# A change to a kernel

A Trainium2 kernel in raw Bass. Each change is traced through the code before it is run; then its result is given, and at the end why.

## The kernel

This version passes the check below. Parts that the changes do not touch are left out, as marked.

~~~python
from contextlib import ExitStack
import numpy as np
import concourse.bass as bass
from concourse import mybir
P = 128
F32 = mybir.dt.float32
I32 = mybir.dt.int32
U32 = mybir.dt.uint32
ALU = mybir.AluOpType
ACT = mybir.ActivationFunctionType
AX = mybir.AxisListType.X
LN_EPS = 1e-5
NORM_EPS = 1e-12
TOPW_EPS = 1e-8
LEVELS = 7
BLOCK = 32
OUTER = LEVELS - 1
INNER = 5
def shape_constants(sequences):
    ident = np.eye(P, dtype=np.float32)
    s = np.arange(P)[:, None] % BLOCK
    t = np.arange(BLOCK)[None, :]
    owned = [s == t] + [((s >> (l + 1)) == (t >> (l + 1))) & ((s >> l) % 2 == 0) & ((t >> l) % 2 == 1)
                        for l in range(INNER)]
    owned = np.stack([np.tile(m, (1, sequences)) for m in owned], axis=1).astype(np.float32)
    experts = np.broadcast_to(np.arange(8, dtype=np.float32), (P, 8)).copy()
    return ident, owned, experts
def decoder_kernel(nc, x, ctx, ctxT, wq, wk, wv, wg, wo, xwT, gateT, downT, down_b, up, up_b,
                   ident_c, owned_c, experts_c, out):
    B, T, D = x.shape
    H = wq.shape[1] // P
    KC = D // P
    GB = 4
    NG = B // GB
    N = GB * T
    E = gateT.shape[1]
    EJ = downT.shape[1] // P
    assert T == P and D == 256 and N == 512 and E == 8
    with ExitStack() as stack:
        def sb(name, shape, dt=F32):
            return stack.enter_context(nc.sbuf_tensor(name, shape, dt))
        def bank(name):
            return stack.enter_context(nc.psum_tensor(name, [P, 512], F32))
        def sem(name):
            return stack.enter_context(nc.semaphore(name))
        wq_sb, wk_sb, wv_sb, wg_sb = (sb(n, [P, KC, H * P]) for n in ("wq_sb", "wk_sb", "wv_sb", "wg_sb"))
        wo_sb = sb("wo_sb", [P, H, D])
        xw_sb = sb("xw_sb", [P, KC, D])
# ... lines 49 to 54 left out
        N_IN = GB * BLOCK
# ... lines 56 to 62 left out
        x_res = sb("x_res", [P, GB, D])
        ctx_sb = sb("ctx_sb", [P, GB, D])
        ctxT_sb = sb("ctxT_sb", [P, KC, GB, T])
# ... lines 66 to 81 left out
        attnT = sb("attnT", [P, GB, T])
        o_sb = sb("o_sb", [P, GB, P])
        oT_sb = sb("oT_sb", [P, H, N])
        x_mid = sb("x_mid", [P, GB, D])
# ... lines 86 to 108 left out
        bank_q, bank_k, bank_gv, bank_lo, bank_hi, bank_o, tail0, tail1 = (
            bank(n) for n in ("bank_q", "bank_k", "bank_gv", "bank_lo", "bank_hi", "bank_o", "tail0", "tail1"))
        tails = (tail0, tail1)
        w_in, c_in, x_in, ctx_in, out_free = (sem(n) for n in ("w_in", "c_in", "x_in", "ctx_in", "out_free"))
        consts_set = sem("consts_set")
        g_mm, q_mm, k_mm, v_mm, norm_mm, level_mm, o_mm, oT_mm = (
            sem(n) for n in ("g_mm", "q_mm", "k_mm", "v_mm", "norm_mm", "level_mm", "o_mm", "oT_mm"))
        tail_mm = (sem("tail_mm0"), sem("tail_mm1"))
        tail_free = (sem("tail_free0"), sem("tail_free1"))
        alpha_set, q_set, k_set, oT_set, attnT_set = (
            sem(n) for n in ("alpha_set", "q_set", "k_set", "oT_set", "attnT_set"))
# ... lines 120 to 122 left out
        ln_stat, ln_var, ln_out = sem("ln_stat"), sem("ln_var"), sem("ln_out")
        ln_rstd, rnorm_set, x_res_set = sem("ln_rstd"), sem("rnorm_set"), sem("x_res_set")
        row_stat, max_set, pooled_set, gate_max_set, logits_set, small, weighted = (
            sem(n) for n in ("row_stat", "max_set", "pooled_set", "gate_max_set", "logits_set", "small", "weighted"))
        (WO0, WO1, PROJ0, PROJ1, XT0, XT1, X2T0, X2T1, SCORES, PT, AV0, AV1, X3T0, X3T1,
         GATE, H0, H1, H2, H3, WT, UP0, UP1) = range(22)
        def fills(i, f):
            if isinstance(i, int) and i == 0:
                return 0
            return 11 * i - 10 + f // 2 - (1 if isinstance(i, int) and i == NG and f > XT1 else 0)
        def norms_done(i, k):
            if isinstance(i, int) and i == 0:
                return 0
            return 3 * i - 2 + k - (1 if isinstance(i, int) and i == NG else 0)
        def positive(engine, s, value):
            if not isinstance(value, int) or value > 0:
                engine.wait_ge(s, value)
        def view(tensor, start, dims):
            whole = tensor[:]
            return bass.AP(whole.tensor, whole.offset + start, [list(whole.ap[0])] + dims)
        N_W, N_C = 16 * 11, 16 * 3
        block = stack.enter_context(nc.Block())
        @block.sync
        def _(sp):
            def load_x(i):
                sp.dma_start(x_next[:], x[bass.ts(i, GB)].rearrange("b t d -> t b d")).then_inc(x_in, 16)
            def load_ctx(i):
                for c in range(KC):
                    sp.dma_start(ctxT_sb[:, c], ctxT[bass.ts(i, GB), P * c:P * c + P].rearrange("b p t -> p b t")
                                 ).then_inc(ctx_in, 16)
            def load_ctx2(i):
                sp.dma_start(ctx_sb[:], ctx[bass.ts(i, GB)].rearrange("b t d -> t b d")).then_inc(ctx_in, 16)
            load_x(0)
            for dst, src in ((ident, ident_c), (owned, owned_c), (experts, experts_c)):
                sp.dma_start(dst[:], src).then_inc(c_in, 16)
            for dst, src in ((wg_sb, wg), (wq_sb, wq), (wk_sb, wk), (wv_sb, wv)):
                sp.dma_start(dst[:], src.rearrange("(c p) n -> p c n", p=P)).then_inc(w_in, 16)
            load_ctx(0)
            load_ctx2(0)
            sp.dma_start(wo_sb[:], wo.rearrange("(h p) n -> p h n", p=P)).then_inc(w_in, 16)
            for dst, src in ((xw_sb, xwT), (gate_sb, gateT), (down_sb, downT)):
                sp.dma_start(dst[:], src.rearrange("(c p) n -> p c n", p=P)).then_inc(w_in, 16)
            sp.dma_start(downb_sb[:], down_b).then_inc(w_in, 16)
            sp.dma_start(up_sb[:], up.rearrange("(j p) n -> p j n", p=P)).then_inc(w_in, 16)
            sp.dma_start(upb_sb[:], up_b).then_inc(w_in, 16)
            sp.wait_ge(ln_out, 1)
            sp.wait_ge(x_res_set, 1)
            load_x(1)
            def store(i):
                for f in (UP0, UP1):
                    sp.wait_ge(tail_free[f % 2], fills(i, f) + 1)
                sp.dma_start(out[bass.ts(i - 1, GB)].rearrange("b t d -> t b d"), out_sb[:]).then_inc(out_free, 16)
            def body(i, last):
                sp.wait_ge(tail_mm[1], fills(i, PROJ1) + 1)
                load_ctx(i)
                if not last:
                    sp.wait_ge(x_res_set, i + 1)
                    sp.wait_ge(ln_out, norms_done(i, 0) + 1)
                    load_x(i + 1)
                sp.wait_ge(tail_mm[1], fills(i, AV1) + 1)
                load_ctx2(i)
                store(i)
# ... lines 185 to 187 left out
            store(NG)
            sp.wait_ge(out_free, 16 * (NG + 1))
        @block.gpsimd
        def _(pool):
            nc.gpsimd.memset(neg_half[:], -0.5)
            nc.gpsimd.memset(ones[:], 1.0)
            nc.gpsimd.memset(out_sb[:], 0.0).then_inc(out_free, 16)
            nc.gpsimd.memset(attnT[:], 0.0).then_inc(consts_set, 1)
            pool.wait_ge(consts_set, 1)
            def ln_power(i, k):
                pool.wait_ge(ln_var, norms_done(i, k) + 1)
                positive(pool, ln_out, norms_done(i, k))
                nc.gpsimd.tensor_tensor(rstd[:], var_eps[:], neg_half[:, 0:GB], ALU.pow).then_inc(ln_rstd, 1)
            def keep_x(i):
                pool.wait_ge(x_in, 16 * (i + 1))
                if not (isinstance(i, int) and i == 0):
                    for f in (WO0, WO1):
                        pool.wait_ge(tail_free[f], fills(i, f) + 1)
                nc.gpsimd.tensor_tensor(pool_scratch[:], neg_half[:, 0:1], neg_half[:, 0:1], ALU.mult)
                nc.gpsimd.tensor_copy(x_res[:], x_next[:]).then_inc(x_res_set, 1)
            def reciprocal_norms(n, par):
                pool.wait_ge(norm_sq_set, n + 1)
                if not (isinstance(n, int) and n < 2):
                    pool.wait_ge(v_set, n - 1)
                    pool.wait_ge(o_set, n - 1)
                nc.gpsimd.tensor_tensor(rnorm[:, par].rearrange("p a b -> p (a b)"),
                                        norm_sq[:].rearrange("p a b -> p (a b)"), neg_half[:],
                                        ALU.pow).then_inc(rnorm_set, 1)
            def body(i, tail):
                ln_power(i, 0)
                keep_x(i)
                if tail:
                    ln_power(i, 1)
                reciprocal_norms(i * H, 0)
                for h in range(H):
                    if tail and h == 4:
                        ln_power(i, 2)
                    if h < H - 1:
                        reciprocal_norms(i * H + h + 1, (h + 1) % 2)
# ... lines 227 to 232 left out
        def _(act):
            def head_in(n, par):
                act.wait_ge(g_mm, n + 1)
                if not (isinstance(n, int) and n < 2):
                    act.wait_ge(level_mm, LEVELS * (n - 1))
                nc.scalar.activation(alpha[:, par], bank_gv[:], ACT.Sigmoid).then_inc(alpha_set, 1)
                act.wait_ge(q_mm, n + 1)
                positive(act, norm_mm, n)
                nc.scalar.copy(q_raw[:, par], bank_q[:])
                nc.scalar.activation(squares[:, 0], bank_q[:], ACT.Square).then_inc(q_set, 1)
                act.wait_ge(k_mm, n + 1)
                nc.scalar.copy(qk_dec[:, par, 1], bank_k[:])
                nc.scalar.activation(squares[:, 1], bank_k[:], ACT.Square).then_inc(k_set, 1)
            def oT_out(n, h):
                act.wait_ge(oT_mm, n + 1)
                nc.scalar.copy(oT_sb[:, h], bank_o[:]).then_inc(oT_set, 1)
            def expand(n):
                positive(act, o_mm, n)
                act.wait_ge(level_mm, LEVELS * (n + 1))
                outer = bank_o[:].rearrange("p (b t) -> p b t", b=GB)
                for r in range(3):
                    lo, t0 = BLOCK * r, BLOCK * (r + 1) if r != 1 else 2 * BLOCK
                    nc.scalar.copy(attnT[lo:lo + BLOCK, :, t0:T], outer[lo:lo + BLOCK, :, t0:T])
                act.wait_ge(blocks_set, n + 1)
                for r in range(T // BLOCK):
                    lo = BLOCK * r
                    last = nc.scalar.copy(attnT[lo:lo + BLOCK, :, lo:lo + BLOCK], blocks[lo:lo + BLOCK])
                last.then_inc(attnT_set, 1)
            def pre(i, heads, tail):
                if tail:
                    for f in (PROJ0, PROJ1):
                        act.wait_ge(tail_mm[f % 2], fills(i, f) + 1)
                        nc.scalar.copy(projT[:, f % 2].rearrange("p b t -> p (b t)"),
                                       tails[f % 2][:]).then_inc(tail_free[f % 2], 1)
                if heads:
                    for f in (XT0, XT1):
                        act.wait_ge(tail_mm[f % 2], fills(i, f) + 1)
                        nc.scalar.copy(xnT[:, f % 2], tails[f % 2][:]).then_inc(tail_free[f % 2], 1)
            def gelu(i, f):
                j = f - H0
                act.wait_ge(tail_mm[f % 2], fills(i, f) + 1)
                nc.scalar.activation(hidden[:, j], tails[f % 2][:], ACT.Gelu,
                                     bias=downb_sb[:, j:j + 1]).then_inc(tail_free[f % 2], 1)
            def tail_piece(i, s):
                if s == 1 or s == 5:
                    for f in (X2T0, X2T1) if s == 1 else (X3T0, X3T1):
                        act.wait_ge(tail_mm[f % 2], fills(i, f) + 1)
                        nc.scalar.copy(xnT2[:, f % 2], tails[f % 2][:]).then_inc(tail_free[f % 2], 1)
                if s == 2:
                    act.wait_ge(max_set, i)
                    for b in range(GB):
                        last = nc.scalar.activation(probs[:, b], tail0[:, T * b:T * b + T], ACT.Exp,
                                                    bias=neg_max[:, b:b + 1], accum_out=prob_sum[:, b:b + 1])
                    last.then_inc(tail_free[0], 1)
                if s == 3:
                    act.wait_ge(tail_mm[1], fills(i, PT) + 1)
                    nc.scalar.copy(probsT[:].rearrange("p b t -> p (b t)"), tail1[:]).then_inc(tail_free[1], 1)
                if s == 6:
                    act.wait_ge(logits_set, i)
                    nc.scalar.activation(gate_exp[:], logits[:], ACT.Exp).then_inc(gate_exp_set, 1)
                    gelu(i, H0)
                if s == 7:
                    gelu(i, H3)
            def late_piece(i, s):
                if s == 6:
                    gelu(i, H1)
                    gelu(i, H2)
            def body(i, tail):
                pre(i, True, tail)
                head_in(i * H, 0)
                for h in range(H):
                    n = i * H + h
                    if h < H - 1:
                        head_in(n + 1, (h + 1) % 2)
                    if h > 0:
                        oT_out(n - 1, h - 1)
                    if tail:
                        tail_piece(i, h)
                    expand(n)
                    if tail:
                        late_piece(i, h)
                oT_out(i * H + H - 1, H - 1)
            act.wait_ge(consts_set, 1)
            body(0, False)
            act.wait_ge(w_in, N_W)
            with act.Fori(1, NG) as i:
                body(i, True)
            pre(NG, False, True)
            for s in range(H):
                tail_piece(NG, s)
                late_piece(NG, s)
        @block.vector
        def _(dve):
            def wait_first(s, value):
                dve.wait_ge(s, value)
                nc.vector.memset(scratch[:], 0.0)
            def layernorm(i, k, src):
                base = norms_done(i, k)
                for b in range(GB):
                    last = nc.vector.bn_stats(stats[:, b], src[:, b])
                last.then_inc(ln_stat, 1)
                wait_first(ln_stat, 2 * base + 1)
                for b in range(GB):
                    last = nc.vector.bn_aggr(mean_var[:, b], stats[:, b])
                last.then_inc(ln_stat, 1)
                dve.wait_ge(ln_stat, 2 * base + 2)
                nc.vector.tensor_scalar(var_eps[:], mean_var[:, :, 1], LN_EPS, None, ALU.add).then_inc(ln_var, 1)
                dve.wait_ge(ln_rstd, base + 1)
                if k == 1 and not (isinstance(i, int) and i == NG):
                    dve.wait_ge(tail_mm[1], fills(i, XT1) + 1)
                elif k == 2:
                    dve.wait_ge(tail_mm[1], fills(i, X2T1) + 1)
                for b in range(GB):
                    last = nc.vector.tensor_scalar(xn[:, b], src[:, b], mean_var[:, b, 0:1], rstd[:, b:b + 1],
                                                   ALU.subtract, ALU.mult)
                last.then_inc(ln_out, 1)
            def q_decayed(n, par):
                dve.wait_ge(q_set, n + 1)
                dve.wait_ge(alpha_set, n + 1)
                if not (isinstance(n, int) and n < 2):
                    dve.wait_ge(level_mm, LEVELS * (n - 1))
                nc.vector.tensor_tensor(qk_dec[:, par, 0], q_raw[:, par], alpha[:, par], ALU.mult).then_inc(level0_set, 1)
            def decay(n, par, l):
                w = 2 ** (l - 1)
                m = N // (2 * w)
                src = spans if l > 1 else alpha
                off = (0 if l > 1 else par * N) + (0 if l < 3 else 2 * (N // 2 - N // 2 ** (l - 1)))
                pair = view(qk_dec, par * 2 * N + w, [[N - w, 2], [2 * w, m], [1, w]])
                other = view(src, off, [[1, 2], [2, m], [0, w]])
                dve.wait_ge(level_mm, LEVELS * n + l)
                dve.wait_ge(k_set, n + 1) if l == 1 else dve.wait_ge(span_set, 5 * n + l - 1)
                dve.wait_ge(level0_set, n + 1) if l == 1 else dve.wait_ge(decayed, OUTER * n + l - 1)
                nc.vector.tensor_tensor(pair, pair, other, ALU.mult).then_inc(decayed, 1)
                if l < LEVELS - 1:
                    to = 2 * (N // 2 - N // 2 ** l)
                    nc.vector.tensor_tensor(spans[:, to:to + m], view(src, off, [[2, m]]),
                                            view(src, off + 1, [[2, m]]), ALU.mult).then_inc(span_set, 1)
            def mask(n, half):
                slots = slice(0, 4) if half == 0 else slice(4, 6)
                of_bank = (bank_lo, bank_hi)[half][:, 0:(4 if half == 0 else 2) * N_IN]
                dve.wait_ge(level_mm, LEVELS * n + (3 if half == 0 else 5))
                nc.vector.tensor_tensor(by_level[:, slots].rearrange("p l b t -> p l (b t)"),
                                        of_bank.rearrange("p (l m) -> p l m", m=N_IN),
                                        owned[:, slots], ALU.mult).then_inc(masked, 1)
                if half == 1:
                    dve.wait_ge(masked, 2 * n + 2)
                    positive(dve, attnT_set, n)
                    nc.vector.tensor_reduce(blocks[:].rearrange("p b t -> p (b t)"),
                                            by_level[:].rearrange("p l b t -> p (b t) l"), AX,
                                            ALU.add).then_inc(blocks_set, 1)
            def squares_in(n):
                dve.wait_ge(norm_mm, n + 1)
                positive(dve, rnorm_set, n)
                nc.vector.tensor_scalar(norm_sq[:].rearrange("p a b -> p (a b)"), bank_k[:, 0:2 * GB],
                                        NORM_EPS * NORM_EPS, None, ALU.max).then_inc(norm_sq_set, 1)
            def v_scaled(n, par):
                dve.wait_ge(v_mm, n + 1)
                dve.wait_ge(rnorm_set, n + 1)
                if not (isinstance(n, int) and n < 2):
                    dve.wait_ge(o_mm, n - 1)
                nc.vector.tensor_tensor(v_sb[:, par], bank_gv[:].rearrange("p (b v) -> p b v", b=GB),
                                        rnorm[:, par, 1].unsqueeze(2).broadcast_to([P, GB, P]),
                                        ALU.mult).then_inc(v_set, 1)
            def o_scaled(n, par):
                dve.wait_ge(o_mm, n + 1)
                positive(dve, oT_mm, n)
                nc.vector.tensor_tensor(o_sb[:], bank_o[:].rearrange("p (b v) -> p b v", b=GB),
                                        rnorm[:, par, 0].unsqueeze(2).broadcast_to([P, GB, P]),
                                        ALU.mult).then_inc(o_set, 1)
            SMALL = 11
# ... lines 403 to 435 left out
            def tail_piece(i, s):
                if s == 0:
                    dve.wait_ge(x_res_set, i)
                    for f in (WO0, WO1):
                        dve.wait_ge(tail_mm[f], fills(i, f) + 1)
                        nc.vector.tensor_tensor(x_mid[:, 2 * f:2 * f + 2],
                                                tails[f][:].rearrange("p (b d) -> p b d", b=2),
                                                x_res[:, 2 * f:2 * f + 2], ALU.add).then_inc(tail_free[f], 1)
                    for f in (WO0, WO1):
                        dve.wait_ge(tail_free[f], fills(i, f) + 1)
                    layernorm(i, 1, x_mid)
                if s == 2:
                    dve.wait_ge(tail_mm[0], fills(i, SCORES) + 1)
                    nc.vector.tensor_reduce(prob_rsum[:], tail0[:].rearrange("p (b t) -> p b t", b=GB), AX,
                                            ALU.max).then_inc(row_stat, 1)
                    dve.wait_ge(row_stat, 2 * (i - 1) + 1)
                    nc.vector.tensor_scalar(neg_max[:], prob_rsum[:], -1.0, None, ALU.mult).then_inc(max_set, 1)
                if s == 4:
                    dve.wait_ge(tail_free[0], fills(i, SCORES) + 1)
                    nc.vector.reciprocal(prob_rsum[:], prob_sum[:]).then_inc(row_stat, 1)
                    dve.wait_ge(row_stat, 2 * (i - 1) + 2)
                    for f in (AV0, AV1):
                        dve.wait_ge(tail_mm[f % 2], fills(i, f) + 1)
                        for m in range(2):
                            b = 2 * (f - AV0) + m
                            ins = nc.vector.scalar_tensor_tensor(
                                out=x_mid[:, b], in0=tails[f % 2][:, D * m:D * m + D], scalar=prob_rsum[:, b:b + 1],
                                in1=x_mid[:, b], op0=ALU.mult, op1=ALU.add)
                        ins.then_inc(tail_free[f % 2], 1)
                    for f in (AV0, AV1):
                        dve.wait_ge(tail_free[f % 2], fills(i, f) + 1)
                    layernorm(i, 2, x_mid)
                if s == 5:
# ... lines 469 to 480 left out
                if s == 7:
                    for j in range(EJ):
                        f = H0 + j
                        dve.wait_ge(tail_free[f % 2], fills(i, f) + 1)
                        ins = nc.vector.tensor_tensor(
                            hidden[:, j].rearrange("p (b t) -> p b t", b=GB),
# ... lines 487 to 489 left out
            def late_piece(i, s):
                if s == 6:
                    softmaxed_gate(i)
                if s == 7:
                    dve.wait_ge(tail_mm[1], fills(i, WT) + 1)
                    nc.vector.tensor_copy(weightT[:].rearrange("e b t -> e (b t)"), tail1[0:E, :]).then_inc(tail_free[1], 1)
                    dve.wait_ge(out_free, 16 * i)
                    for f in (UP0, UP1):
                        k = f - UP0
                        dve.wait_ge(tail_mm[k], fills(i, f) + 1)
                        nc.vector.tensor_tensor(out_sb[:, 2 * k:2 * k + 2],
                                                tails[k][:].rearrange("p (b d) -> p b d", b=2),
                                                x_mid[:, 2 * k:2 * k + 2], ALU.add).then_inc(tail_free[k], 1)
            def head_start(n, par):
                squares_in(n)
                v_scaled(n, par)
            def body(i, tail):
                dve.wait_ge(x_in, 16 * (i + 1))
                layernorm(i, 0, x_next)
                if tail:
                    tail_piece(i, 0)
                q_decayed(i * H, 0)
                head_start(i * H, 0)
                for h in range(H):
                    n, par = i * H + h, h % 2
                    decay(n, par, 1)
                    decay(n, par, 2)
                    if h > 0:
                        o_scaled(n - 1, 1 - par)
                    if tail and h > 0:
                        tail_piece(i, h)
                    decay(n, par, 3)
                    if h < H - 1:
                        q_decayed(n + 1, 1 - par)
                    decay(n, par, 4)
                    mask(n, 0)
                    decay(n, par, 5)
                    decay(n, par, 6)
                    mask(n, 1)
                    if h < H - 1:
                        head_start(n + 1, 1 - par)
                    if tail:
                        late_piece(i, h)
                o_scaled(i * H + H - 1, (H - 1) % 2)
            dve.wait_ge(c_in, N_C)
            body(0, False)
            with dve.Fori(1, NG) as i:
                body(i, True)
            for s in range(H):
                tail_piece(NG, s)
                late_piece(NG, s)
        @block.tensor
        def _(pe):
            mm = nc.tensor.matmul
            def project(w, dst, h):
                for c in range(KC):
                    last = mm(dst[:], w[:, c, P * h:P * h + P], xnT[:, c], start=(c == 0), stop=(c == KC - 1))
                return last
            def project_g(n, h):
                positive(pe, v_set, n)
                project(wg_sb, bank_gv, h).then_inc(g_mm, 1)
            def project_q(n, h):
                positive(pe, q_set, n)
                project(wq_sb, bank_q, h).then_inc(q_mm, 1)
            def project_k(n, h):
                positive(pe, norm_sq_set, n)
                project(wk_sb, bank_k, h).then_inc(k_mm, 1)
            def project_v(n, h):
                pe.wait_ge(alpha_set, n + 1)
                for b in range(GB):
                    for c in range(KC):
                        last = mm(bank_gv[:, P * b:P * b + P], xnT[:, c, T * b:T * b + T], wv_sb[:, c, P * h:P * h + P],
                                  start=(c == 0), stop=(c == KC - 1))
                last.then_inc(v_mm, 1)
            def norms(n):
                pe.wait_ge(q_set, n + 1)
                pe.wait_ge(k_set, n + 1)
                for a in range(2):
                    for b in range(GB):
                        last = mm(bank_k[:, GB * a + b:GB * a + b + 1], squares[:, a, T * b:T * b + T], ones[:, 0:1],
                                  start=True, stop=True)
                last.then_inc(norm_mm, 1)
            def block_products(dst, slot, left, right):
                for b in range(GB):
                    for r in range(T // BLOCK):
                        at = T * b + BLOCK * r
                        to = slot * GB * BLOCK + b * BLOCK
                        last = mm(dst[BLOCK * r:BLOCK * r + BLOCK, to:to + BLOCK], left[:, at:at + BLOCK],
                                  right[:, at:at + BLOCK], start=True, stop=True)
                return last
            def level(n, par, l):
                q, k = qk_dec[:, par, 0], qk_dec[:, par, 1]
                if l > 0:
                    pe.wait_ge(decayed, OUTER * n + l)
                if l == 0:
                    pe.wait_ge(level0_set, n + 1)
                    pe.wait_ge(k_set, n + 1)
                    pe.wait_ge(q_set, n + 1)
                    positive(pe, masked, 2 * n)
                    block_products(bank_lo, 0, k, q_raw[:, par])
                    last = block_products(bank_lo, 1, k, q)
                elif l < 3:
                    last = block_products(bank_lo, l + 1, k, q)
                elif l < INNER:
                    last = block_products(bank_hi, l - 3, k, q)
                else:
                    if l == INNER:
                        positive(pe, oT_set, n)
                    w = 2 ** l
                    for b in range(GB):
                        for s in range(0, T, 2 * w):
                            at = T * b + s
                            last = mm(bank_o[s:s + w, at + w:at + 2 * w], k[:, at:at + w], q[:, at + w:at + 2 * w],
                                      start=True, stop=True)
                last.then_inc(level_mm, 1)
            def attend(n, par):
                pe.wait_ge(attnT_set, n + 1)
                pe.wait_ge(v_set, n + 1)
                for b in range(GB):
                    last = mm(bank_o[:, P * b:P * b + P], attnT[:, b], v_sb[:, par, b], start=True, stop=True)
                last.then_inc(o_mm, 1)
            def attend_transposed(n):
                pe.wait_ge(o_set, n + 1)
                for b in range(GB):
                    last = nc.tensor.transpose(bank_o[:, P * b:P * b + P], o_sb[:, b], ident[:])
                last.then_inc(oT_mm, 1)
            def fill(i, f):
                positive(pe, tail_free[f % 2], fills(i, f))
                return tails[f % 2]
            def transposed(i, f0):
                for c in range(KC):
                    dst = fill(i, f0 + c)
                    for b in range(GB):
                        last = nc.tensor.transpose(dst[:, T * b:T * b + T], xn[:, b, P * c:P * c + P], ident[:])
                    last.then_inc(tail_mm[(f0 + c) % 2], 1)
            def pre(i, heads, tail):
                if tail:
                    pe.wait_ge(ctx_in, 16 * (KC + 1) * i)
                    pe.wait_ge(oT_set, H * i)
                    for f in (WO0, WO1):
                        dst = fill(i, f)
                        for m in range(2):
                            b = 2 * f + m
                            for h in range(H):
                                last = mm(dst[:, D * m:D * m + D], oT_sb[:, h, T * b:T * b + T], wo_sb[:, h],
                                          start=(h == 0), stop=(h == H - 1))
                        last.then_inc(tail_mm[f], 1)
                    for f in (PROJ0, PROJ1):
                        j = f - PROJ0
                        dst = fill(i, f)
                        for c in range(KC):
                            last = mm(dst[:], xw_sb[:, c, P * j:P * j + P], ctxT_sb[:, c].rearrange("p b t -> p (b t)"),
                                      start=(c == 0), stop=(c == KC - 1))
                        last.then_inc(tail_mm[j], 1)
                if heads:
                    pe.wait_ge(ln_out, norms_done(i, 0) + 1)
                    transposed(i, XT0)
                    pe.wait_ge(tail_free[1], fills(i, XT1) + 1)
                    pe.wait_ge(tail_free[0], fills(i, XT0) + 1)
            def tail_piece(i, s):
                if s == 0:
                    pe.wait_ge(ln_out, norms_done(i, 1) + 1)
                    transposed(i, X2T0)
                if s == 1:
                    pe.wait_ge(tail_free[0], fills(i, X2T0) + 1)
                    pe.wait_ge(tail_free[1], fills(i, X2T1) + 1)
                    dst = fill(i, SCORES)
                    for b in range(GB):
                        for c in range(KC):
                            last = mm(dst[:, T * b:T * b + T], xnT2[:, c, T * b:T * b + T], projT[:, c, b],
                                      start=(c == 0), stop=(c == KC - 1))
                    last.then_inc(tail_mm[0], 1)
                if s == 2:
                    pe.wait_ge(tail_free[0], fills(i, SCORES) + 1)
                    dst = fill(i, PT)
                    for b in range(GB):
                        last = nc.tensor.transpose(dst[:, T * b:T * b + T], probs[:, b], ident[:])
                    last.then_inc(tail_mm[1], 1)
                if s == 3:
                    pe.wait_ge(tail_free[1], fills(i, PT) + 1)
                    for f in (AV0, AV1):
                        dst = fill(i, f)
# ... lines 672 to 687 left out
                if s == 5 or s == 6:
                    for f in (H0,) if s == 5 else (H1, H2, H3):
                        j = f - H0
                        dst = fill(i, f)
                        for c in range(KC):
                            last = mm(dst[:], down_sb[:, c, P * j:P * j + P], xnT2[:, c], start=(c == 0),
                                      stop=(c == KC - 1))
                        last.then_inc(tail_mm[f % 2], 1)
                if s == 7:
                    pe.wait_ge(small, 11 * i)
                    dst = fill(i, WT)
                    for b in range(GB):
                        last = nc.tensor.transpose(dst[0:E, T * b:T * b + T], weight[:, b], ident[:])
                    last.then_inc(tail_mm[1], 1)
                    pe.wait_ge(weighted, i)
                    pe.wait_ge(tail_free[1], fills(i, WT) + 1)
                    for f in (UP0, UP1):
                        dst = fill(i, f)
                        for m in range(2):
# ... lines 707 to 709 left out
                                   start=(j == 0), stop=False)
                            last = mm(dst[:, D * m:D * m + D], weightT[:, b], upb_sb[:], start=False, stop=True)
                        last.then_inc(tail_mm[f % 2], 1)
            def body(i, tail):
                pre(i, True, tail)
                n = i * H
                project_g(n, 0)
                project_q(n, 0)
                project_k(n, 0)
                project_v(n, 0)
                norms(n)
                for h in range(H):
                    n, par, more = i * H + h, h % 2, h < H - 1
                    if more:
                        project_g(n + 1, h + 1)
                    level(n, par, 0)
                    if more:
                        project_q(n + 1, h + 1)
                    level(n, par, 1)
                    if h > 0:
                        attend(n - 1, 1 - par)
                    if more:
                        project_k(n + 1, h + 1)
                    level(n, par, 2)
                    if h > 0:
                        attend_transposed(n - 1)
                    level(n, par, 3)
                    if more:
                        project_v(n + 1, h + 1)
                    level(n, par, 4)
                    if more:
                        norms(n + 1)
                    level(n, par, 5)
                    level(n, par, 6)
                    if tail:
                        tail_piece(i, h)
                attend(n, par)
                attend_transposed(n)
            pe.wait_ge(c_in, N_C)
            pe.wait_ge(consts_set, 1)
            pe.wait_ge(w_in, N_W)
            body(0, False)
            with pe.Fori(1, NG) as i:
                body(i, True)
            pre(NG, False, True)
            for s in range(H):
                tail_piece(NG, s)
def kernel(x, ctx_1024, L0_attn_Wq, L0_attn_Wk, L0_attn_Wv, L0_attn_Wg, L0_attn_Wo, L0_xattn_W,
           L0_ffn_gate_w, L0_ffn_down_w, L0_ffn_down_b, L0_ffn_up_w, L0_ffn_up_b):
    import concourse.bacc as bacc
    from concourse.bass_utils import run_bass_kernel_spmd
    E, BN, D = L0_ffn_down_w.shape
    ident, owned, experts = shape_constants(4)
    arrays = {
        "x": x,
        "ctx": ctx_1024,
        "ctxT": np.transpose(ctx_1024, (0, 2, 1)),
        "wq": L0_attn_Wq, "wk": L0_attn_Wk, "wv": L0_attn_Wv, "wg": L0_attn_Wg, "wo": L0_attn_Wo,
        "xwT": np.transpose(L0_xattn_W),
        "gateT": np.transpose(L0_ffn_gate_w),
        "downT": np.transpose(np.reshape(L0_ffn_down_w, (E * BN, D))),
        "down_b": np.transpose(np.reshape(L0_ffn_down_b, (E * BN // P, P))),
        "up": np.reshape(np.transpose(L0_ffn_up_w, (0, 2, 1)), (E * BN, D)),
        "up_b": L0_ffn_up_b,
        "ident_c": ident, "owned_c": owned, "experts_c": experts,
    }
    arrays = {name + "_dram": np.ascontiguousarray(a) for name, a in arrays.items()}
    nc = bacc.Bacc("TRN2", target_bir_lowering=False, num_devices=1)
    args = [nc.dram_tensor(name, a.shape, mybir.dt.from_np(a.dtype), kind="ExternalInput").ap()
            for name, a in arrays.items()]
    out = nc.dram_tensor("out_dram", x.shape, F32, kind="ExternalOutput").ap()
    decoder_kernel(nc, *args, out)
    r = run_bass_kernel_spmd(nc, [arrays], core_ids=[0])
    return r.results[0]["out_dram"]
~~~

## The check

Each version is built for the chip and then run in the instruction-level simulator with its race detector on. The run must end, and the outputs must be finite and agree with the reference within bounds. A version can fail by a data race, a semaphore race, a deadlock, NaN or inf, wrong values, a read of memory that it has not written, or a refusal by the build. The simulator fills memory that was never written with NaN and refuses most reads of bytes that still belong to an earlier tile.

## Change 1, to the kernel above

~~~diff
--- before.py
+++ after.py
@@ -109,6 +109,7 @@
         bank_q, bank_k, bank_gv, bank_lo, bank_hi, bank_o, tail0, tail1 = (
             bank(n) for n in ("bank_q", "bank_k", "bank_gv", "bank_lo", "bank_hi", "bank_o", "tail0", "tail1"))
         tails = (tail0, tail1)
+        wg_in, wq_in, wk_in, wv_in = (sem(n) for n in ("wg_in", "wq_in", "wk_in", "wv_in"))
         w_in, c_in, x_in, ctx_in, out_free = (sem(n) for n in ("w_in", "c_in", "x_in", "ctx_in", "out_free"))
         consts_set = sem("consts_set")
         g_mm, q_mm, k_mm, v_mm, norm_mm, level_mm, o_mm, oT_mm = (
@@ -124,7 +125,7 @@
         ln_rstd, rnorm_set, x_res_set = sem("ln_rstd"), sem("rnorm_set"), sem("x_res_set")
         row_stat, max_set, pooled_set, gate_max_set, logits_set, small, weighted = (
             sem(n) for n in ("row_stat", "max_set", "pooled_set", "gate_max_set", "logits_set", "small", "weighted"))
-        (WO0, WO1, PROJ0, PROJ1, XT0, XT1, X2T0, X2T1, SCORES, PT, AV0, AV1, X3T0, X3T1,
+        (PROJ0, PROJ1, XT0, XT1, WO0, WO1, X2T0, X2T1, SCORES, PT, AV0, AV1, X3T0, X3T1,
          GATE, H0, H1, H2, H3, WT, UP0, UP1) = range(22)
         def fills(i, f):
             if isinstance(i, int) and i == 0:
@@ -140,7 +141,7 @@
         def view(tensor, start, dims):
             whole = tensor[:]
             return bass.AP(whole.tensor, whole.offset + start, [list(whole.ap[0])] + dims)
-        N_W, N_C = 16 * 11, 16 * 3
+        N_W, N_C = 16 * 7, 16 * 3
         block = stack.enter_context(nc.Block())
         @block.sync
         def _(sp):
@@ -155,8 +156,8 @@
             load_x(0)
             for dst, src in ((ident, ident_c), (owned, owned_c), (experts, experts_c)):
                 sp.dma_start(dst[:], src).then_inc(c_in, 16)
-            for dst, src in ((wg_sb, wg), (wq_sb, wq), (wk_sb, wk), (wv_sb, wv)):
-                sp.dma_start(dst[:], src.rearrange("(c p) n -> p c n", p=P)).then_inc(w_in, 16)
+            for dst, src, s in ((wg_sb, wg, wg_in), (wq_sb, wq, wq_in), (wk_sb, wk, wk_in), (wv_sb, wv, wv_in)):
+                sp.dma_start(dst[:], src.rearrange("(c p) n -> p c n", p=P)).then_inc(s, 16)
             load_ctx(0)
             load_ctx2(0)
             sp.dma_start(wo_sb[:], wo.rearrange("(h p) n -> p h n", p=P)).then_inc(w_in, 16)
@@ -202,7 +203,7 @@
                 pool.wait_ge(x_in, 16 * (i + 1))
                 if not (isinstance(i, int) and i == 0):
                     for f in (WO0, WO1):
-                        pool.wait_ge(tail_free[f], fills(i, f) + 1)
+                        pool.wait_ge(tail_free[f % 2], fills(i, f) + 1)
                 nc.gpsimd.tensor_tensor(pool_scratch[:], neg_half[:, 0:1], neg_half[:, 0:1], ALU.mult)
                 nc.gpsimd.tensor_copy(x_res[:], x_next[:]).then_inc(x_res_set, 1)
             def reciprocal_norms(n, par):
@@ -215,10 +216,10 @@
                                         ALU.pow).then_inc(rnorm_set, 1)
             def body(i, tail):
                 ln_power(i, 0)
+                reciprocal_norms(i * H, 0)
                 keep_x(i)
                 if tail:
                     ln_power(i, 1)
-                reciprocal_norms(i * H, 0)
                 for h in range(H):
                     if tail and h == 4:
                         ln_power(i, 2)
@@ -249,10 +250,11 @@
             def expand(n):
                 positive(act, o_mm, n)
                 act.wait_ge(level_mm, LEVELS * (n + 1))
-                outer = bank_o[:].rearrange("p (b t) -> p b t", b=GB)
-                for r in range(3):
-                    lo, t0 = BLOCK * r, BLOCK * (r + 1) if r != 1 else 2 * BLOCK
-                    nc.scalar.copy(attnT[lo:lo + BLOCK, :, t0:T], outer[lo:lo + BLOCK, :, t0:T])
+                near = bank_q[:, 0:GB * BLOCK].rearrange("p (b t) -> p b t", b=GB)
+                far = bank_q[:, GB * BLOCK:3 * GB * BLOCK].rearrange("p (b t) -> p b t", b=GB)
+                for lo in (0, 2 * BLOCK):
+                    nc.scalar.copy(attnT[lo:lo + BLOCK, :, lo + BLOCK:lo + 2 * BLOCK], near[lo:lo + BLOCK])
+                nc.scalar.copy(attnT[0:T // 2, :, T // 2:T], far[0:T // 2])
                 act.wait_ge(blocks_set, n + 1)
                 for r in range(T // BLOCK):
                     lo = BLOCK * r
@@ -300,24 +302,26 @@
             def body(i, tail):
                 pre(i, True, tail)
                 head_in(i * H, 0)
+                if tail:
+                    oT_out(i * H - 1, H - 1)
                 for h in range(H):
                     n = i * H + h
                     if h < H - 1:
                         head_in(n + 1, (h + 1) % 2)
+                    if tail:
+                        tail_piece(i, h)
+                    expand(n)
                     if h > 0:
                         oT_out(n - 1, h - 1)
                     if tail:
-                        tail_piece(i, h)
-                    expand(n)
-                    if tail:
                         late_piece(i, h)
-                oT_out(i * H + H - 1, H - 1)
             act.wait_ge(consts_set, 1)
             body(0, False)
             act.wait_ge(w_in, N_W)
             with act.Fori(1, NG) as i:
                 body(i, True)
             pre(NG, False, True)
+            oT_out(NG * H - 1, H - 1)
             for s in range(H):
                 tail_piece(NG, s)
                 late_piece(NG, s)
@@ -437,12 +441,13 @@
                 if s == 0:
                     dve.wait_ge(x_res_set, i)
                     for f in (WO0, WO1):
-                        dve.wait_ge(tail_mm[f], fills(i, f) + 1)
-                        nc.vector.tensor_tensor(x_mid[:, 2 * f:2 * f + 2],
-                                                tails[f][:].rearrange("p (b d) -> p b d", b=2),
-                                                x_res[:, 2 * f:2 * f + 2], ALU.add).then_inc(tail_free[f], 1)
+                        k = f - WO0
+                        dve.wait_ge(tail_mm[k], fills(i, f) + 1)
+                        nc.vector.tensor_tensor(x_mid[:, 2 * k:2 * k + 2],
+                                                tails[k][:].rearrange("p (b d) -> p b d", b=2),
+                                                x_res[:, 2 * k:2 * k + 2], ALU.add).then_inc(tail_free[k], 1)
                     for f in (WO0, WO1):
-                        dve.wait_ge(tail_free[f], fills(i, f) + 1)
+                        dve.wait_ge(tail_free[f % 2], fills(i, f) + 1)
                     layernorm(i, 1, x_mid)
                 if s == 2:
                     dve.wait_ge(tail_mm[0], fills(i, SCORES) + 1)
@@ -500,41 +505,43 @@
                         nc.vector.tensor_tensor(out_sb[:, 2 * k:2 * k + 2],
                                                 tails[k][:].rearrange("p (b d) -> p b d", b=2),
                                                 x_mid[:, 2 * k:2 * k + 2], ALU.add).then_inc(tail_free[k], 1)
-            def head_start(n, par):
-                squares_in(n)
-                v_scaled(n, par)
             def body(i, tail):
                 dve.wait_ge(x_in, 16 * (i + 1))
                 layernorm(i, 0, x_next)
                 if tail:
+                    o_scaled(i * H - 1, (H - 1) % 2)
+                q_decayed(i * H, 0)
+                squares_in(i * H)
+                v_scaled(i * H, 0)
+                if tail:
                     tail_piece(i, 0)
-                q_decayed(i * H, 0)
-                head_start(i * H, 0)
                 for h in range(H):
-                    n, par = i * H + h, h % 2
+                    n, par, more = i * H + h, h % 2, h < H - 1
                     decay(n, par, 1)
                     decay(n, par, 2)
-                    if h > 0:
-                        o_scaled(n - 1, 1 - par)
                     if tail and h > 0:
                         tail_piece(i, h)
                     decay(n, par, 3)
-                    if h < H - 1:
+                    mask(n, 0)
+                    decay(n, par, 4)
+                    if more:
                         q_decayed(n + 1, 1 - par)
-                    decay(n, par, 4)
-                    mask(n, 0)
+                    if h > 0:
+                        o_scaled(n - 1, 1 - par)
                     decay(n, par, 5)
+                    if more:
+                        squares_in(n + 1)
                     decay(n, par, 6)
                     mask(n, 1)
-                    if h < H - 1:
-                        head_start(n + 1, 1 - par)
+                    if more:
+                        v_scaled(n + 1, 1 - par)
                     if tail:
                         late_piece(i, h)
-                o_scaled(i * H + H - 1, (H - 1) % 2)
             dve.wait_ge(c_in, N_C)
             body(0, False)
             with dve.Fori(1, NG) as i:
                 body(i, True)
+            o_scaled(NG * H - 1, (H - 1) % 2)
             for s in range(H):
                 tail_piece(NG, s)
                 late_piece(NG, s)
@@ -549,18 +556,19 @@
                 positive(pe, v_set, n)
                 project(wg_sb, bank_gv, h).then_inc(g_mm, 1)
             def project_q(n, h):
-                positive(pe, q_set, n)
+                positive(pe, attnT_set, n - (1 if h > 0 else 0))
                 project(wq_sb, bank_q, h).then_inc(q_mm, 1)
             def project_k(n, h):
                 positive(pe, norm_sq_set, n)
                 project(wk_sb, bank_k, h).then_inc(k_mm, 1)
-            def project_v(n, h):
+            def project_v(n, h, half):
                 pe.wait_ge(alpha_set, n + 1)
-                for b in range(GB):
+                for b in range(GB // 2 * half, GB // 2 * half + GB // 2):
                     for c in range(KC):
                         last = mm(bank_gv[:, P * b:P * b + P], xnT[:, c, T * b:T * b + T], wv_sb[:, c, P * h:P * h + P],
                                   start=(c == 0), stop=(c == KC - 1))
-                last.then_inc(v_mm, 1)
+                if half == 1:
+                    last.then_inc(v_mm, 1)
             def norms(n):
                 pe.wait_ge(q_set, n + 1)
                 pe.wait_ge(k_set, n + 1)
@@ -577,7 +585,7 @@
                         last = mm(dst[BLOCK * r:BLOCK * r + BLOCK, to:to + BLOCK], left[:, at:at + BLOCK],
                                   right[:, at:at + BLOCK], start=True, stop=True)
                 return last
-            def level(n, par, l):
+            def level(n, par, l, more):
                 q, k = qk_dec[:, par, 0], qk_dec[:, par, 1]
                 if l > 0:
                     pe.wait_ge(decayed, OUTER * n + l)
@@ -594,15 +602,16 @@
                     last = block_products(bank_hi, l - 3, k, q)
                 else:
                     if l == INNER:
-                        positive(pe, oT_set, n)
+                        pe.wait_ge(q_set, n + (2 if more else 1))
                     w = 2 ** l
                     for b in range(GB):
                         for s in range(0, T, 2 * w):
-                            at = T * b + s
-                            last = mm(bank_o[s:s + w, at + w:at + 2 * w], k[:, at:at + w], q[:, at + w:at + 2 * w],
+                            at, to = T * b + s, (0 if l == INNER else GB * BLOCK) + w * b
+                            last = mm(bank_q[s:s + w, to:to + w], k[:, at:at + w], q[:, at + w:at + 2 * w],
                                       start=True, stop=True)
                 last.then_inc(level_mm, 1)
             def attend(n, par):
+                positive(pe, oT_set, n)
                 pe.wait_ge(attnT_set, n + 1)
                 pe.wait_ge(v_set, n + 1)
                 for b in range(GB):
@@ -622,30 +631,25 @@
                     for b in range(GB):
                         last = nc.tensor.transpose(dst[:, T * b:T * b + T], xn[:, b, P * c:P * c + P], ident[:])
                     last.then_inc(tail_mm[(f0 + c) % 2], 1)
-            def pre(i, heads, tail):
-                if tail:
-                    pe.wait_ge(ctx_in, 16 * (KC + 1) * i)
-                    pe.wait_ge(oT_set, H * i)
-                    for f in (WO0, WO1):
-                        dst = fill(i, f)
-                        for m in range(2):
-                            b = 2 * f + m
-                            for h in range(H):
-                                last = mm(dst[:, D * m:D * m + D], oT_sb[:, h, T * b:T * b + T], wo_sb[:, h],
-                                          start=(h == 0), stop=(h == H - 1))
-                        last.then_inc(tail_mm[f], 1)
-                    for f in (PROJ0, PROJ1):
-                        j = f - PROJ0
-                        dst = fill(i, f)
-                        for c in range(KC):
-                            last = mm(dst[:], xw_sb[:, c, P * j:P * j + P], ctxT_sb[:, c].rearrange("p b t -> p (b t)"),
-                                      start=(c == 0), stop=(c == KC - 1))
-                        last.then_inc(tail_mm[j], 1)
-                if heads:
-                    pe.wait_ge(ln_out, norms_done(i, 0) + 1)
-                    transposed(i, XT0)
-                    pe.wait_ge(tail_free[1], fills(i, XT1) + 1)
-                    pe.wait_ge(tail_free[0], fills(i, XT0) + 1)
+            def cross_keys(i):
+                pe.wait_ge(ctx_in, 16 * (KC + 1) * i)
+                for f in (PROJ0, PROJ1):
+                    j = f - PROJ0
+                    dst = fill(i, f)
+                    for c in range(KC):
+                        last = mm(dst[:], xw_sb[:, c, P * j:P * j + P], ctxT_sb[:, c].rearrange("p b t -> p (b t)"),
+                                  start=(c == 0), stop=(c == KC - 1))
+                    last.then_inc(tail_mm[j], 1)
+            def output_projection(i):
+                pe.wait_ge(oT_set, H * i)
+                for f in (WO0, WO1):
+                    dst = fill(i, f)
+                    for m in range(2):
+                        b = 2 * (f - WO0) + m
+                        for h in range(H):
+                            last = mm(dst[:, D * m:D * m + D], oT_sb[:, h, T * b:T * b + T], wo_sb[:, h],
+                                      start=(h == 0), stop=(h == H - 1))
+                    last.then_inc(tail_mm[f % 2], 1)
             def tail_piece(i, s):
                 if s == 0:
                     pe.wait_ge(ln_out, norms_done(i, 1) + 1)
@@ -710,48 +714,71 @@
                                    start=(j == 0), stop=False)
                             last = mm(dst[:, D * m:D * m + D], weightT[:, b], upb_sb[:], start=False, stop=True)
                         last.then_inc(tail_mm[f % 2], 1)
-            def body(i, tail):
-                pre(i, True, tail)
+            def body(i, tail, first=False):
                 n = i * H
+                if tail:
+                    cross_keys(i)
+                pe.wait_ge(ln_out, norms_done(i, 0) + 1)
+                transposed(i, XT0)
+                pe.wait_ge(tail_free[1], fills(i, XT1) + 1)
+                pe.wait_ge(tail_free[0], fills(i, XT0) + 1)
+                if first:
+                    pe.wait_ge(wg_in, 16)
                 project_g(n, 0)
+                if tail:
+                    attend(n - 1, (H - 1) % 2)
+                if first:
+                    pe.wait_ge(wq_in, 16)
                 project_q(n, 0)
+                if first:
+                    pe.wait_ge(wk_in, 16)
                 project_k(n, 0)
-                project_v(n, 0)
+                if tail:
+                    attend_transposed(n - 1)
+                if first:
+                    pe.wait_ge(wv_in, 16)
+                project_v(n, 0, 0)
                 norms(n)
+                project_v(n, 0, 1)
+                if tail:
+                    output_projection(i)
                 for h in range(H):
                     n, par, more = i * H + h, h % 2, h < H - 1
+                    level(n, par, 0, more)
                     if more:
                         project_g(n + 1, h + 1)
-                    level(n, par, 0)
+                    level(n, par, 1, more)
                     if more:
                         project_q(n + 1, h + 1)
-                    level(n, par, 1)
+                    level(n, par, 2, more)
+                    if more:
+                        project_k(n + 1, h + 1)
+                    level(n, par, 3, more)
                     if h > 0:
                         attend(n - 1, 1 - par)
                     if more:
-                        project_k(n + 1, h + 1)
-                    level(n, par, 2)
+                        project_v(n + 1, h + 1, 0)
+                    level(n, par, 4, more)
+                    if more:
+                        norms(n + 1)
+                    level(n, par, 5, more)
+                    if more:
+                        project_v(n + 1, h + 1, 1)
+                    level(n, par, 6, more)
                     if h > 0:
                         attend_transposed(n - 1)
-                    level(n, par, 3)
-                    if more:
-                        project_v(n + 1, h + 1)
-                    level(n, par, 4)
-                    if more:
-                        norms(n + 1)
-                    level(n, par, 5)
-                    level(n, par, 6)
                     if tail:
                         tail_piece(i, h)
-                attend(n, par)
-                attend_transposed(n)
             pe.wait_ge(c_in, N_C)
             pe.wait_ge(consts_set, 1)
+            body(0, False, first=True)
             pe.wait_ge(w_in, N_W)
-            body(0, False)
             with pe.Fori(1, NG) as i:
                 body(i, True)
-            pre(NG, False, True)
+            cross_keys(NG)
+            attend(NG * H - 1, (H - 1) % 2)
+            attend_transposed(NG * H - 1)
+            output_projection(NG)
             for s in range(H):
                 tail_piece(NG, s)
 def kernel(x, ctx_1024, L0_attn_Wq, L0_attn_Wk, L0_attn_Wv, L0_attn_Wg, L0_attn_Wo, L0_xattn_W,
~~~

### Trace

1. The diff, in order.
 - New semaphores `wg_in, wq_in, wk_in, wv_in`; four weight DMAs move to them; `N_W` becomes 16 * 7.
 - Fill numbering: PROJ 0, 1; XT 2, 3; WO 4, 5; the rest unchanged. `keep_x` uses `f % 2`.
 - Pool: `reciprocal_norms(i * H, 0)` goes before `keep_x`.
 - ACT: `expand` reads levels 5 and 6 from `bank_q`, not `bank_o`; `oT_out` moves after `expand`, and the last head's into the next body.
 - DVE: WO indices; `o_scaled`, `q_decayed`, `mask`, `squares_in`, `v_scaled` move.
 - PE: `project_q` waits on `attnT_set`; `project_v` is halved; levels 5 and 6 write `bank_q`; `attend` waits on `oT_set`; `pre` is split; the body is reordered.

2. Weights. The DMAs still on `w_in` are wo, xw, gate, down, downb, up, upb: seven, so 112 agrees with `N_W`. PE waits `wg_in`, `wq_in`, `wk_in`, `wv_in` at 16, each before that matrix's first use. One DMA feeds each, so a full 16 means landed, as the Trainium skill's DMA page requires. Tail weights are first read in `cross_keys(1)`, after `pe.wait_ge(w_in, N_W)`. ACT also waits there before `downb_sb`.

3. Fill numbers. For i = 1, PROJ gives 11 - 10 + 0 = 1 (XT of body 0 was fill 0), XT 2, WO 3, X2T 4, UP 11; for i = 2 PROJ is 12. PE order is now `cross_keys`, `transposed(i, XT0)`, `output_projection`, matching. At i = NG there is no XT: PROJ 11NG-10, and WO has 2 - 1, so 11NG-9. Consistent. Parities are 4→0 and 5→1, and `tails[k]` uses k = 0, 1. `b = 2 * (f - WO0) + m` covers 0 to 3.

4. `bank_q` layout. Level 5 writes rows s = 0 and 64, 32 each, columns 32b to 32b+31. `near` is columns 0 to 127 as 4 × 32, read at lo = 0 and 64 into attnT columns 32–63 and 96–127. Level 6 writes rows 0–63, columns 128 + 64b; `far` is 128 to 383 as 4 × 64, read into rows 0–63, columns 64–127. These are the same attnT regions as the old three copies: (0, 32..), (32, 64..), (64, 96..). Every byte read is written; 384 columns fit one bank.

5. Does `project_q` overwrite something still being read? For head n+1 with h+1 > 0 it waits `attnT_set` ≥ n, so `expand(n-1)` is finished. The old `q_set` wait is gone: at n = 0, `project_q(1, 1)` has no wait at all. But PE has already passed `pe.wait_ge(q_set, n + 1)` in `level(0, 0)`, so both ACT reads of head 0 are over. With h = 0 in a later body, `attnT_set` ≥ n covers all earlier expansions.

6. Does level 5 overwrite head n+1's projection before ACT reads it? `pe.wait_ge(q_set, n + (2 if more else 1))` demands head_in(n+1)'s Square, issued after the `q_raw` copy on ACT's FIFO. `expand(n)` waits `LEVELS * (n + 1)`, and the next writer, `project_q(n+2)`, waits `attnT_set` ≥ n+1. The bank is handed over cleanly, so no collision.

7. `bank_o`. Writers are `attend(n)` and `attend_transposed(n)`. `attend` waits `oT_set` ≥ n, so `oT_out(n-1)` has read; the transpose waits `o_set` ≥ n+1. Levels no longer use it, so the removed wait in `level` has nothing left to protect.

8. `bank_gv`, `bank_k`. `project_g(n+1)` waits `v_set` n+1. Both halves of `project_v` wait `alpha_set`; `v_mm` rises only with half 1, so `v_scaled` sees four blocks. `norms(n+1)` waits `k_set` n+2, and `project_k` waits `norm_sq_set`. `squares` is guarded by `norm_mm` in `head_in`.

9. `bank_lo`, `bank_hi`. `mask(n, 0)` moves before decay 4 and needs 7n+3, that is, levels 0–2. Level 0 of n+1 waits `masked` 2n+2. The reduce waits `masked` 2n+2 and `attnT_set` n. Unharmed.

10. Double buffers across bodies. `attend(7)` now runs in body 1 and reads `v_sb` parity 1. `v_scaled(8)` writes parity 0; `v_scaled(9)` waits `o_mm` 8, which is attend(7). `rnorm` parity 1 is rewritten by `reciprocal_norms(9)`, which waits `o_set` 8. `oT_sb` slot 0 is rewritten by `oT_out(8)`, which needs `oT_mm` 9; PE issues that transpose after `output_projection(1)`, and the tensor page keeps matmuls in program order. `attnT` is rewritten by `expand(8)` after `o_mm` 8.

11. Deadlock in a middle head n. DVE needs levels 0, 1 for decays 1, 2. PE: level 0, g(n+1) on `v_set` n+1 (made last head), level 1, q(n+1) on expand(n-1), level 2, k(n+1) on `norm_sq_set` n+1. `head_in(n+1)` therefore needs nothing past decay 2. DVE's tail piece sits before decay 3; what it printed-waits for comes from PE's previous tail piece or an ACT tail piece after that `head_in`. Then `q_decayed(n+1)` gets `q_set`; `o_scaled(n-1)` needs attend(n-1), placed after level 3. That waits `oT_set` n-1, from `oT_out(n-2)`, issued after `expand(n-1)`. `squares_in(n+1)` follows decay 5 and needs norms, placed after level 4. No cycle.

12. End of head: `expand(n)` precedes `oT_out(n-1)`. The former needs level 6 and `blocks_set`, the latter `attend_transposed(n-1)`, which follows level 6 and `o_set` n. At h = 6, PE's H3 fill needs ACT's late `gelu(i, H1)`; before it ACT needs `oT_mm` for head 5, issued before that tail piece. Closes.

13. Body start, i = 1. PE: PROJ, XT, g(8), attend(7), q(8), k(8), transpose(7), v half, norms, v half, WO. ACT: PROJ and XT copies, `head_in(8)`, `oT_out(7)`. DVE: layernorm 0, `o_scaled(7)`, `q_decayed(8)`, `squares_in(8)`, `v_scaled(8)`, tail 0. Pool: power 0, norms(8), `keep_x`, power 1. Had norms(8) stayed after `keep_x`, Pool would await WO's release, which DVE gives only after `v_scaled(8)`; the move removes that cycle. From DVE `keep_x` needs only the WO adds, made before layernorm 1's `ln_rstd` wait. `layernorm(i, 1)` waits XT1 before overwriting `xn`.

14. The end. `attend(8NG-1)` finds `oT_set` 8NG-1 from the last body; ACT frees PROJ in `pre(NG, False, True)`, then copies oT; `output_projection(NG)` waits 8NG. DVE runs `o_scaled` before its tail. SP's loads and stores keep their waits; PROJ1 now comes earlier than before.

15. Left out: `softmaxed_gate`, parts of the tail pieces and Pool's ending; the verdict rests on the printed lines. The riskiest access is levels 5 and 6 writing `bank_q` between a new projection and its successor. It is closed by the `q_set` wait at level 5 on one side and the `attnT_set` wait in `project_q` on the other. No fault was found; the forecast is a pass.

Verdict before the run: it passes the check (chance of passing: 90 in 100).

### Result

The version passed the check.

## Why change 1 passed

A near version deadlocked:

~~~text
DeadlockException: Deadlock detected!
simulate(): machine quiescent with 41 timeline(s) still parked — deadlock:
  Core 0: PE waits for ACT, ACT waits for PE.
  The program has branches, so an instruction said to be still to come may never run.
  Core 0: PE is stuck at I-
~~~

From that version to this one:

~~~diff
--- before.py
+++ after.py
@@ -557,5 +557,5 @@
                 project(wg_sb, bank_gv, h).then_inc(g_mm, 1)
             def project_q(n, h):
-                positive(pe, attnT_set, n)
+                positive(pe, attnT_set, n - (1 if h > 0 else 0))
                 project(wq_sb, bank_q, h).then_inc(q_mm, 1)
             def project_k(n, h):
~~~

The easiest place to break is `bank_q`, which now holds both the next head's projection and this head's levels 5 and 6. Within head n, PE issues `project_q(n + 1, h + 1)` after level 1, long before level 6. The printed line `positive(pe, attnT_set, n - (1 if h > 0 else 0))` then asks for `attnT_set` ≥ n, which `expand(n - 1)` supplies. That is late enough to protect ACT's reads of `near` and `far`.

The near version's `positive(pe, attnT_set, n)` asks for n + 1 in that call, which only `expand(n)` supplies. ACT reaches `expand(n)` after `head_in(n + 1)`, which waits on the very `q_mm` increment PE has not issued; `expand(n)` also needs level 6, still behind PE's wait. At the first head PE would need 1 while ACT needs `q_mm` ≥ 2. This fits "PE waits for ACT, ACT waits for PE"; the message as printed names no instruction, so the lines are read from the code, and this one line is all that differs from the version that passed. With h = 0 no subtraction is needed: the last `expand` precedes the next body's `head_in` on ACT.

The rule comes from the code: a wait must not ask for an increment whose producer needs work queued behind that wait.

The trace in hindsight. The forecast was right. Step 11 decided it with "q(n+1) on expand(n-1)", and steps 5 and 6 showed the same bound still protects `bank_q`. Step 11's list of what DVE's tail piece waits for is too short: at `s == 4` it also needs `ln_rstd` from Pool's `ln_power(i, 2)`, and its SCORES release comes from ACT's piece two heads earlier, but neither closes a cycle. Step 15's closing pair also misses the last head of a body, where no `project_q` follows level 1; there the `attnT_set` wait in `attend(n - 1)`, before level 5, protects the reads of `expand(n - 1)`. Step 13's cycle, had `reciprocal_norms` stayed after `keep_x`, follows from the code but is not run. Steps 11 and 12 rest partly on left-out tail pieces, and step 14 on printed ends of the loops; taking H as 8 is inferred from pieces such as `s == 7`, since the weight shape is not printed. The pass settles the doubt about a cycle through unseen tail lines in the simulator; it settles nothing about the chip.

To carry over. When a PSUM bank gains a second use and a projection issued one head ahead must wait for its readers, check that the count asked for comes from an expansion that does not itself need that projection or work queued behind it. Check the first call of a body separately, since there the count differs by one.
